# A change to a kernel

A Trainium2 kernel in Tile for eight cores. Each change is traced through the code before it is run; then its result is given, and at the end why.

## The inputs

From the reference program:

~~~python
kernel_name = 'mk_adj_resnorm_d2_adj_128_e95858'
def setup_float32(seed: int = 0):
    np.random.seed(seed)
    _w = jnp.asarray
    def _rec_inputs():
        import jax
        import jax.numpy as jnp
        _gk = jax.random.key(0)
        x = -0.000929 + 1 * jax.random.normal(jax.random.fold_in(_gk, 1), (3327, 128), jnp.float32)
        _w = (1.0 + jnp.arange(3327, dtype=jnp.float32)) ** -0.5
        _w = _w / _w.mean()
        _pij = jnp.clip(0.00480914 * _w[:, None] * _w[None, :], 0.0, 1.0)
        _a = jax.random.uniform(jax.random.fold_in(_gk, 2), (3327, 3327)) < _pij
        _a = jnp.logical_or(_a, jnp.eye(3327, dtype=bool))
        _af = _a.astype(jnp.float32)
        adj = _af
        return x, adj
    x, adj = _rec_inputs()
    def _L0_gnn_setup():
        import jax, jax.numpy as jnp
        import numpy as np
        N = 8192
        D = 128
        EDGE_P = 0.005
        key = jax.random.key(0)
        kx, ka, kb = jax.random.split(key, 3)
        x = jax.random.normal(kx, (N, D), dtype=jnp.float32)
        adj = (jax.random.uniform(ka, (N, N)) < EDGE_P).astype(jnp.float32)
        adj = jnp.maximum(adj, jnp.eye(N, dtype=jnp.float32))
        beta = jax.random.uniform(kb, (1,), dtype=jnp.float32)
        return {'x': x, 'adj': adj, 'beta': beta}
    _L0_gnn_all = _L0_gnn_setup()
    _L0_gnn_in = {k: v for k, v in _L0_gnn_all.items() if k in ('beta', )}
    del _L0_gnn_all
    def _L1_gnn_setup():
        import jax, jax.numpy as jnp
        import numpy as np
        N = 1024
        D = 128
        H = 8
        key = jax.random.key(0)
        ks = jax.random.split(key, 7)
        s = (D * H) ** (-0.5)
        return {'x': jax.random.normal(ks[0], (N, D), dtype=jnp.float32), 'spatial_encoding': jax.random.normal(ks[1], (N, N), dtype=jnp.float32), 'edge_encoding': jax.random.normal(ks[2], (N, N), dtype=jnp.float32), 'Wq': jax.random.normal(ks[3], (D * H, D), dtype=jnp.float32) * s, 'Wk': jax.random.normal(ks[4], (D * H, D), dtype=jnp.float32) * s, 'Wv': jax.random.normal(ks[5], (D * H, D), dtype=jnp.float32) * s, 'Wo': jax.random.normal(ks[6], (D, D * H), dtype=jnp.float32) * s}
    _L1_gnn_all = _L1_gnn_setup()
    _L1_gnn_in = {k: v for k, v in _L1_gnn_all.items() if k in ('Wq', 'Wk', 'Wv', 'Wo', )}
    del _L1_gnn_all
    return {
        "x": x,
        "adj": adj,
        "L0_gnn_beta": _L0_gnn_in["beta"],
        "L1_gnn_Wq": _L1_gnn_in["Wq"],
        "L1_gnn_Wk": _L1_gnn_in["Wk"],
        "L1_gnn_Wv": _L1_gnn_in["Wv"],
        "L1_gnn_Wo": _L1_gnn_in["Wo"],
    }
def setup_inputs():
    return {k: jnp.asarray(v).astype(jnp.bfloat16) for k, v in setup_float32(0).items()}
~~~

## The kernel

This version passes the check below.

~~~python
import concourse.bass as bass
import concourse.tile as tile
from concourse import mybir
from concourse.masks import make_identity
from concourse.kernels.custom_comms.mesh import tile_mesh_allgather_device
N = 3327
NP = 3328
D = 128
H = 8
NT = 26
NBK = 7
BW = 480
WC = [60] * 6 + [56]
XW = NT * 60
HG = 4
GL = 417 * 128
PAD = 144
OTL = PAD + 53376
CH = 416
GROUPS = [list(range(8))]
BF = mybir.dt.bfloat16
F32 = mybir.dt.float32
ACTF = mybir.ActivationFunctionType
ALU = mybir.AluOpType
AX = mybir.AxisListType
PSUM = bass.MemoryType.PSUM
LR = 105
SAFE = 40.0
RT = [(0, 104), (104, 104), (208, 104), (312, 105)]
def input_shard_spec():
    return {}
def kernel(tc, ins, outs):
    nc = tc.nc
    x, adj, beta = ins["x"], ins["adj"], ins["L0_gnn_beta"]
    wq, wk, wv, wo = ins["L1_gnn_Wq"], ins["L1_gnn_Wk"], ins["L1_gnn_Wv"], ins["L1_gnn_Wo"]
    out = outs[0]
    scale = float(D) ** -0.5
    pid = nc.partition_id()
    r416 = pid * 416
    r56 = pid * 56
    row_first = (r416 + 3326) % 3327
    row_last = (r416 + 415) % 3327
    off = 128 - pid * 16
    qkv_d = [nc.dram_tensor(n, [H, GL], BF) for n in ("q_scr", "k_scr", "v_scr")]
    ot_d = nc.dram_tensor("o_scr", [H + 1, OTL], F32)
    shift_d = [nc.dram_tensor(f"shift{g}", [4, NP], BF) for g in range(HG)]
    e_in = [nc.dram_tensor(f"e_own{b}", [128, NT * w], BF) for b, w in enumerate(WC)]
    e_d = [nc.dram_tensor(f"e_all{b}", [8, 128, NT * w], BF) for b, w in enumerate(WC)]
    pools = []
    psum_pools = []
    def mkpool(name, bufs, **kw):
        p = tc.alloc_tile_pool(name=name, bufs=bufs, **kw)
        pools.append(p)
        return p
    persist = mkpool("persist", 1)
    lw = mkpool("lw", 1)
    epool = mkpool("epool", 2)
    qk = mkpool("qk", 2)
    ps_s = tc.alloc_tile_pool(name="ps_s", bufs=2, space=PSUM)
    ps_v = tc.alloc_tile_pool(name="ps_v", bufs=1, space=PSUM)
    pro = tc.alloc_tile_pool(name="pro", bufs=1)
    ident = persist.tile([128, 128], BF, name="ident")
    x1 = persist.tile([128, 4, D], F32, name="x1")
    woT = persist.tile([128, H, D], BF, name="woT")
    fin = persist.tile([128, 4, D], BF, name="fin")
    mhalf = persist.tile([128, 1], F32, name="mhalf")
    eps_l0 = persist.tile([128, 1], F32, name="eps_l0")
    x_nat = persist.tile([128, NT, D], BF, name="x_nat")
    xT = persist.tile([128, NP], BF, name="xT")
    nb = persist.tile([128, NP], F32, name="nb")
    xl = persist.tile([128, 4, D], BF, name="xl")
    xlT = persist.tile([128, 4, 128], BF, name="xlT")
    nl = persist.tile([128, 4], F32, name="nl")
    nl_bg = persist.tile([128, 4], F32, name="nl_bg")
    beta_bc = persist.tile([128, 1], F32, name="beta_bc")
    wT = [persist.tile([128, H, 128], BF, name=f"wT{i}") for i in range(3)]
    bnext = persist.tile([128, D], F32, name="bnext")
    bsend = persist.tile([128, D], F32, name="bsend")
    def load_rows(dst, src, t, eng):
        if t == 0:
            eng.dma_start(out=dst[0:1], in_=src[bass.ds(row_first, 1), :])
            eng.dma_start(out=dst[1:105], in_=src[bass.ds(r416, 104), :])
        elif t < 3:
            eng.dma_start(out=dst[0:105], in_=src[bass.ds(r416 + (104 * t - 1), 105), :])
        else:
            eng.dma_start(out=dst[0:104], in_=src[bass.ds(r416 + 311, 104), :])
            eng.dma_start(out=dst[104:105], in_=src[bass.ds(row_last, 1), :])
    deferred = [False]
    def later(f):
        if deferred[0]:
            return f
        f()
    def ln_a(h, nr):
        st = lw.tile([128, 6], F32, name="ln_st")
        mv = lw.tile([128, 2], F32, name="ln_mv", bufs=2)
        rs = lw.tile([128, 1], F32, name="ln_rs", bufs=2)
        nc.vector.bn_stats(out=st[:nr], in_=h)
        nc.vector.bn_aggr(out=mv[:nr], in_=st[:nr])
        nc.gpsimd.tensor_scalar(out=rs[:nr], in0=mv[:nr, 1:2], scalar1=1e-5, scalar2=None, op0=ALU.add)
        nc.gpsimd.tensor_tensor(out=rs[:nr], in0=rs[:nr], in1=mhalf[:nr], op=ALU.pow)
        return mv, rs
    def ln_b(h, nr, o, ln):
        nc.vector.tensor_scalar(out=o, in0=h, scalar1=ln[0][:nr, 0:1], scalar2=ln[1][:nr], op0=ALU.subtract, op1=ALU.mult)
    def big(name):
        return lw.tile([128, NP], BF, name=name, tag="big", bufs=3)
    def e_rows(b, dst, eng):
        if b < 6:
            eng.dma_start(out=dst[0:60], in_=adj[bass.ds(pid * 60 + BW * b, 60), :])
        else:
            eng.dma_start(out=dst[0:55], in_=adj[bass.ds(r56 + 2880, 55), :])
            eng.dma_start(out=dst[55:56], in_=adj[bass.ds((r56 + 2935) % 3327, 1), :])
    def e_load(b0):
        a = qk.tile([128, NP], BF, name="qT" if b0 == 0 else "kT") if b0 < 4 else big("adj_e") if b0 == 6 else pro.tile([128, NP], BF, name="xsq", tag="xsq")
        nc.gpsimd.memset(a[:, N:NP], 0.0)
        e_rows(b0, a[0:60, 0:N], nc.sync)
        if b0 < 6:
            e_rows(b0 + 1, a[60:120, 0:N], nc.sync)
        return a
    def stile(shape, dt):
        return ps_s.tile(shape, dt, name="s", tag="s")
    def l0_mask_a(adjt, nr, c0, w):
        md = lw.tile([128, CH], F32, name="madd", bufs=2)
        nc.gpsimd.tensor_scalar(out=md[:nr, 0:w], in0=adjt[:nr, c0:c0 + w], scalar1=1e9, scalar2=-1e9,
                                op0=ALU.mult, op1=ALU.add)
        return md
    def l0_mask_b(cs, md, nr, c0, w):
        nc.vector.scalar_tensor_tensor(out=cs[:nr, c0:c0 + w], in0=cs[:nr, c0:c0 + w], scalar=beta_bc[:nr],
                                       in1=md[:nr, 0:w], op0=ALU.mult, op1=ALU.add)
    def l0_softmax(st, nm=8, parts=1, mid=lambda: None):
        nr = st["nr"]
        mx = lw.tile([128, 1], F32, name="mx")
        nc.vector.tensor_reduce(out=mx[:nr], in_=st["mxs"][:nr, 0:nm], op=ALU.max, axis=AX.X, negate=True)
        pr = big("pr")
        nc.gpsimd.memset(pr[:, N:NP], 0.0)
        sm = lw.tile([128, 2], F32, name="sm")
        cuts = [0, N] if parts == 1 else [0, 13 * 128, N]
        for k in range(parts):
            c0, c1 = cuts[k], cuts[k + 1]
            nc.scalar.activation(out=pr[:nr, c0:c1], in_=st["cs"][:nr, c0:c1], func=ACTF.Exp, bias=mx[:nr], scale=1.0,
                                 accum_out=sm[:nr, k:k + 1])
        mid()
        st["pr"], st["sm"] = pr, sm
        if parts == 2:
            st["prT"] = pro.tile([128, NT, 106], BF, name="prT")
        else:
            st["prT"] = lw.tile([128, NP], F32, name="cs")[:].bitcast(BF)[:, 0:NT * 106].rearrange("p (t n) -> p t n", n=106)
    def l0_tr(st, t0, n, mk):
        nr, n = st["nr"], min(n, NT - t0)
        p = mk([128, n, 128], BF)
        for k in range(n):
            nc.tensor.transpose(p[:, k, :nr], st["pr"][:nr, (t0 + k) * 128:(t0 + k + 1) * 128], ident[:nr, :nr])
        return later(lambda: nc.vector.tensor_copy(out=st["prT"][:, t0:t0 + n, :nr], in_=p[:, 0:n, :nr]))
    def l0_pv(st, t, mk, k0, k1):
        nr = st["nr"]
        if k0 == 0:
            st["po"] = mk([128, 128], F32)
        for k in range(k0, k1):
            nc.tensor.matmul(st["po"][:nr], st["prT"][:, k, :nr], x_nat[:, k, :], start=(k == 0), stop=(k == NT - 1))
    def l0_x(st, t):
        nr = st["nr"]
        rv = lw.tile([128, 1], F32, name="rv")
        if t == 0:
            nc.vector.tensor_add(out=st["sm"][:nr, 0:1], in0=st["sm"][:nr, 0:1], in1=st["sm"][:nr, 1:2])
        nc.vector.reciprocal(out=rv[:nr], in_=st["sm"][:nr, 0:1])
        hh = lw.tile([128, D], F32, name="hh")
        nc.vector.scalar_tensor_tensor(out=hh[:nr], in0=st["po"][:nr], scalar=rv[:nr], in1=xl[:nr, t, :],
                                       op0=ALU.mult, op1=ALU.add)
        st["hh"] = hh
        st["ln"] = ln_a(hh[:nr], nr)
    def l0_y(st, t):
        nr = st["nr"]
        x1b = lw.tile([128, D], BF, name="x1b")
        ln_b(st["hh"][:nr], nr, x1b[:nr], st["ln"])
        ln_b(st["hh"][:nr], nr, x1[:nr, t, :], st["ln"])
        st["x1b"] = x1b
    def l0_x1t(st, mk):
        nr = st["nr"]
        p = mk([128, 128], BF)
        nc.tensor.transpose(p[:, :nr], st["x1b"][:nr], ident[:nr, :nr])
        st["x1T"] = lw.tile([128, 128], BF, name="x1T")
        return later(lambda: nc.vector.tensor_copy(out=st["x1T"][:, :nr], in_=p[:, :nr]))
    def l0_qkv(st, t, i, k, mk, use_act):
        nr, i0 = st["nr"], RT[t][0]
        q0 = 0 if t == 0 else 1
        p = mk([128, 512], F32)
        nc.tensor.matmul(p[:nr], st["x1T"][:, :nr], wT[i][:].rearrange("c h m -> c (h m)")[:, k * 512:(k + 1) * 512],
                         start=True, stop=True)
        def out():
            qs = lw.tile([128, 4, 128], BF, name="qs", bufs=6)
            o = qs[:nr].rearrange("p h m -> p (h m)")
            if use_act:
                nc.scalar.copy(out=o, in_=p[:nr])
            else:
                nc.vector.tensor_copy(out=o, in_=p[:nr])
            nc.sync.dma_start(out=qkv_d[i][4 * k:4 * k + 4, (i0 + q0) * 128:(i0 + nr) * 128].rearrange("h (i m) -> i h m", m=128),
                              in_=qs[q0:nr])
        return later(out)
    def e_make(b0, ech, t_from=0, t_to=NT):
        a = adj_e[b0]
        nbk = 2 if b0 < 6 else 1
        w = WC[b0]
        ev = ech[:, 0:nbk * NT * w].rearrange("p (b t c) -> p b t c", b=nbk, c=w)
        for t0 in range(t_from, t_to, 8):
            n = min(8, NT - t0)
            tag = "av" if t0 % 16 == 0 else "misc"
            p = ps_v.tile([128, 8, 128], BF, name=tag, tag=tag)
            for k in range(n):
                nc.tensor.transpose(p[:, k, :nbk * w], a[:nbk * w, (t0 + k) * 128:(t0 + k + 1) * 128], ident[:nbk * w, :nbk * w])
            nc.scalar.activation(out=ev[:, :, t0:t0 + n, :].rearrange("p b t c -> p t b c"),
                                 in_=p[:, 0:n, 0:nbk * w].rearrange("p t (b c) -> p t b c", c=w), func=ACTF.Exp, scale=2.0)
    def e_put(b0, ech, eng):
        w = WC[b0]
        for b in range(max(b0, 1), min(b0 + 2, NBK)):
            eng.dma_start(out=e_in[b][:, :], in_=ech[:, (b - b0) * NT * w:(b - b0 + 1) * NT * w])
    def e_gather(b):
        tile_mesh_allgather_device(tc, e_d[b][:, :, :], e_in[b][:, :], replica_groups=GROUPS)
    def e_fetch(b):
        e = epool.tile([128, 8 * XW], BF, name="E")
        w = WC[b]
        ev = e[:, 0:8 * NT * w]
        nc.sync.dma_start(out=ev.rearrange("p (r f) -> p r f", r=8), in_=e_d[b][:, :, :].rearrange("r p f -> p r f"))
        return ev.rearrange("p (r t c) -> p t r c", r=8, c=w)
    banks = {}
    def misc(shape, dt):
        if "main" not in banks:
            return ps_v.tile(shape, dt, name="misc", tag="misc")
        return banks["main"].tile(shape, dt, name="misc", tag="misc", offset=6 * 2048)
    def alloc_qk():
        qT = qk.tile([128, NP], BF, name="qT")
        kT = qk.tile([128, NP], BF, name="kT")
        vA = qk.tile([128, NT, 80], BF, name="vA")
        nc.gpsimd.memset(qT[:], 0.0)
        nc.gpsimd.memset(kT[:], 1.0)
        nc.gpsimd.memset(vA[:, :, 64:80], 0.0)
        return {"qT": qT, "kT": kT, "vA": vA}
    def memset_v(h):
        h["vT"] = big("vT")
        nc.gpsimd.memset(h["vT"][:, 0:N], 1.0)
        nc.gpsimd.memset(h["vT"][:, N:NP], 0.0)
    def load_qk(h, hg, engs):
        for i, tl in enumerate((h["qT"], h["kT"], h["vT"])):
            for j in range(4):
                d = hg * 4 + j
                eng = engs[3] if i == 2 and j == 3 else engs[i]
                eng.dma_start(out=tl[32 * j:32 * j + 8, 0:N], in_=qkv_d[i][:, bass.ds(off + d * N, N)])
    def load_qk0(i, tl, j, eng):
        eng.dma_start(out=tl[32 * j:32 * j + 8, 0:N], in_=qkv_d[i][:, bass.ds(off + j * N, N)])
    def build_v(h, t0, n, mk):
        n = min(n, NT - t0)
        p = mk([128, n, 128], BF)
        for k in range(n):
            nc.tensor.transpose(p[:, k, :], h["vT"][:, (t0 + k) * 128:(t0 + k + 1) * 128], ident[:])
        return later(lambda: nc.vector.tensor_copy(out=h["vA"][:, t0:t0 + n, 0:64].rearrange("p a (j c) -> p a j c", c=16),
                                                   in_=p[:, 0:n, :].rearrange("p a (j c) -> p a j c", c=32)[:, :, :, 0:16]))
    def l0_tasks(t):
        st = {"nr": LR}
        nr = st["nr"]
        def begin():
            st["cs"] = lw.tile([128, NP], F32, name="cs")
            st["mxs"] = lw.tile([128, 8], F32, name="mxs")
            st["adj"] = big("adj_bg")
            load_rows(st["adj"][:, 0:N], adj, t, nc.gpsimd if t == 1 else nc.sync)
        def chunk(c):
            c0, w = c * CH, min(CH, N - c * CH)
            def start():
                cs = st["cs"]
                nc.vector.tensor_scalar(out=cs[:nr, c0:c0 + w], in0=nb[:nr, c0:c0 + w], scalar1=nl_bg[:nr, t:t + 1],
                                        scalar2=1e-7, op0=ALU.mult, op1=ALU.add)
            def rcp(q0):
                cs, qw = st["cs"], min(104, w - q0)
                if q0 == 0:
                    st["md"] = l0_mask_a(st["adj"], nr, c0, w)
                nc.vector.reciprocal(out=cs[:nr, c0 + q0:c0 + q0 + qw], in_=cs[:nr, c0 + q0:c0 + q0 + qw])
            def mult():
                cs = st["cs"]
                p = misc([128, CH], F32)
                nc.tensor.matmul(p[:nr, 0:w], xlT[:, t, :nr], xT[:, c0:c0 + w], start=True, stop=True)
                return lambda: nc.vector.tensor_mul(out=cs[:nr, c0:c0 + w], in0=p[:nr, 0:w], in1=cs[:nr, c0:c0 + w])
            def mask():
                l0_mask_b(st["cs"], st["md"], nr, c0, w)
            def cmax():
                nc.vector.tensor_reduce(out=st["mxs"][:nr, c:c + 1], in_=st["cs"][:nr, c0:c0 + w], op=ALU.max, axis=AX.X)
            return ([(0.35, start)] + [(0.72, lambda q0=q0: rcp(q0)) for q0 in range(0, w, 104)] +
                    [(0.5, mult, 1), (0.56, mask), (0.5, cmax)])
        tasks = [(0.1, begin)]
        for c in range(8):
            tasks += chunk(c)
        tasks += [(1.0, lambda: l0_softmax(st))]
        tasks += [(1.0, lambda t0=t0: l0_tr(st, t0, 4, misc), 1) for t0 in range(0, NT, 4)]
        tasks += [(0.5, lambda k0=k0: l0_pv(st, t, misc, k0, min(k0 + 4, NT)), 1) for k0 in range(0, NT, 4)]
        tasks += [(0.9, lambda: l0_x(st, t)), (0.8, lambda: l0_y(st, t)), (1.0, lambda: l0_x1t(st, misc), 1)]
        tasks += [(1.0, lambda i=i, k=k: l0_qkv(st, t, i, k, misc, False), 2) for k in range(2) for i in range(3)]
        return tasks
    def bound_squares():
        for i in range(2):
            nc.gpsimd.tensor_mul(out=w2[i][:], in0=wn[i][:], in1=wn[i][:])
    def bound_rows():
        for i in range(2):
            nc.vector.tensor_reduce(out=rsum[:, 8 * i:8 * i + 8], in_=w2[i][:], op=ALU.add, axis=AX.X)
    def score_bound():
        nc.vector.tensor_reduce(out=mwb[:], in_=rsum[:].rearrange("p (i b) -> p i b", i=2), op=ALU.max, axis=AX.X)
        p = misc([1, 2, 128], BF)
        for i in range(2):
            nc.tensor.transpose(p[:, i, :], mwb[:, i:i + 1], ident[:])
        mx2 = pro.tile([1, 2], F32, name="mx2")
        nc.vector.tensor_reduce(out=mx2[:], in_=p[:], op=ALU.max, axis=AX.X)
        fl = persist.tile([1, 1], mybir.dt.int32, name="flag")
        nc.vector.tensor_mul(out=mx2[:, 0:1], in0=mx2[:, 0:1], in1=mx2[:, 1:2])
        nc.vector.tensor_scalar(out=fl[:], in0=mx2[:, 0:1], scalar1=(SAFE / (H * D ** 0.5)) ** 2, scalar2=None, op0=ALU.is_gt)
        return fl
    def row_shift(h, hg):
        d0 = hg * 4
        def rows(n0):
            qn = lw.tile([128, 128], BF, name="f_q")
            for j in range(4):
                nc.sync.dma_start(out=qn[32 * j:32 * j + 8], in_=qkv_d[0][:, bass.ds(off + ((d0 + j) * N + n0), 128)])
            mxs = lw.tile([128, 4, 8], F32, name="f_mx")
            for c in range(8):
                w = min(CH, N - c * CH)
                a = lw.tile([128, CH], BF, name="f_adj")
                nc.sync.dma_start(out=a[:, 0:w], in_=adj[bass.ds(n0, 128), c * CH:c * CH + w])
                a2 = lw.tile([128, CH], F32, name="madd", bufs=2)
                nc.vector.tensor_scalar(out=a2[:, 0:w], in0=a[:, 0:w], scalar1=2.0, scalar2=None, op0=ALU.mult)
                for j in range(4):
                    p = misc([128, 512], F32)
                    nc.tensor.matmul(p[:, 0:w], qn[32 * j:32 * j + 8, :], h["kT"][32 * j:32 * j + 8, c * CH:c * CH + w],
                                     start=True, stop=True)
                    sc = lw.tile([128, CH], F32, name="madd", bufs=2)
                    nc.vector.scalar_tensor_tensor(out=sc[:, 0:w], in0=p[:, 0:w], scalar=scale, in1=a2[:, 0:w],
                                                   op0=ALU.mult, op1=ALU.add)
                    nc.vector.tensor_reduce(out=mxs[:, j, c:c + 1], in_=sc[:, 0:w], op=ALU.max, axis=AX.X)
            mx = lw.tile([128, 4], F32, name="f_m")
            nc.vector.tensor_reduce(out=mx[:], in_=mxs[:], op=ALU.max, axis=AX.X)
            mb = lw.tile([128, 4], BF, name="f_mb")
            nc.vector.tensor_scalar(out=mb[:], in0=mx[:], scalar1=-1.0 / scale, scalar2=None, op0=ALU.mult)
            p = misc([4, 128], BF)
            nc.tensor.transpose(p[:], mb[:], ident[:])
            mt = lw.tile([4, 128], BF, name="f_t")
            nc.vector.tensor_copy(out=mt[:], in_=p[:])
            nc.sync.dma_start(out=shift_d[hg][:, bass.ds(n0, 128)], in_=mt[:])
        with tc.If(flag != 0):
            with tc.For_i(0, 25 * 128, 128) as n0:
                rows(n0)
            rows(N - 128)
            for j in range(4):
                nc.sync.dma_start(out=h["qT"][32 * j + 8:32 * j + 9, 0:N], in_=shift_d[hg][j:j + 1, 0:N])
    prologue = tc.manual_schedule()
    prologue.__enter__()
    nc.scalar.preload_act_table_set("sqrt_and_others")
    nc.vector.memset(x_nat[:, NT - 1, :], 0.0)
    nc.vector.memset(xl[:], 0.0)
    ones_bf = pro.tile([128, 128], BF, name="ones_bf")
    nc.vector.memset(ones_bf[:], 1.0)
    nc.sync.dma_start(out=x_nat[:, 0:13, :], in_=x[0:1664, :].rearrange("(t p) c -> p t c", p=128))
    nc.scalar.dma_start(out=x_nat[:, 13:25, :], in_=x[1664:3200, :].rearrange("(t p) c -> p t c", p=128))
    nc.sync.dma_start(out=x_nat[0:127, 25, :], in_=x[3200:3327, :])
    load_rows(xl[:, 0, :], x, 0, nc.scalar)
    beta_sb = pro.tile([1, 1], BF, name="beta_sb")
    nc.scalar.dma_start(out=beta_sb[:], in_=beta[:].unsqueeze(0))
    make_identity(nc, ident[:])
    adj_e = {0: e_load(0)}
    adj_l0 = big("adj_l0")
    load_rows(adj_l0[:, 0:N], adj, 0, nc.scalar)
    nc.gpsimd.memset(mhalf[:], -0.5)
    nc.gpsimd.memset(eps_l0[:], 1e-7)
    half = persist.tile([128, 1], F32, name="half")
    nc.gpsimd.memset(half[:], 0.5)
    for t in range(1, 4):
        load_rows(xl[:, t, :], x, t, nc.gpsimd)
    adj_e[2] = e_load(2)
    wn = []
    for i, wsrc in enumerate((wq, wk, wv)):
        wt = pro.tile([128, 8, D], BF, name=f"w_nat{i}")
        nc.sync.dma_start(out=wt[:], in_=wsrc[:, :].rearrange("(b p) c -> p b c", p=128))
        wn.append(wt)
    wo_nat = pro.tile([128, 1024], BF, name="wo_nat")
    nc.sync.dma_start(out=wo_nat[:], in_=wo[:, :])
    md0 = epool.tile([128, 8 * XW], BF, name="E")[:, 0:2 * NP].bitcast(F32)
    for c0 in range(0, N, 3 * CH):
        w3 = min(3 * CH, N - c0)
        nc.gpsimd.tensor_scalar(out=md0[:LR, c0:c0 + w3], in0=adj_l0[:LR, c0:c0 + w3], scalar1=1e9, scalar2=-1e9,
                                op0=ALU.mult, op1=ALU.add)
    xsq = pro.tile([128, NP], BF, name="xsq", tag="xsq")
    for t0 in (0, 13):
        p = stile([128, 13, 128], BF)
        for k in range(13):
            nc.tensor.transpose(p[:, k, :], x_nat[:, t0 + k, :], ident[:])
        src = p[:].rearrange("p a b -> p (a b)")
        nc.vector.tensor_copy(out=xT[:, t0 * 128:(t0 + 13) * 128], in_=src)
        nc.scalar.activation(out=xsq[:, t0 * 128:(t0 + 13) * 128], in_=src, func=ACTF.Square)
    nl2 = persist.tile([128, 4], F32, name="nl2")
    sqj = pro.tile([128, 128], F32, name="sqj")
    def local_norms(t0, t1):
        for t in range(t0, t1):
            nc.scalar.activation(out=sqj[:], in_=xl[:, t, :], func=ACTF.Square, accum_out=nl2[:, t:t + 1])
    def local_pow(t0, t1):
        nc.gpsimd.tensor_tensor(out=nl[:, t0:t1], in0=nl2[:, t0:t1], in1=half[:].to_broadcast([128, t1 - t0]), op=ALU.pow)
    def local_t(t0, t1):
        p = misc([128, t1 - t0, 128], BF)
        for t in range(t0, t1):
            nc.tensor.transpose(p[:, t - t0, :], xl[:, t, :], ident[:])
        nc.vector.tensor_copy(out=xlT[:, t0:t1, :], in_=p[:])
    local_norms(0, 1)
    local_pow(0, 1)
    hd = alloc_qk()
    w2 = [pro.tile([128, 8, D], BF, name=f"w2{i}") for i in range(2)]
    rsum = pro.tile([128, 16], F32, name="rsum")
    mwb = pro.tile([128, 2], BF, name="mwb")
    local_t(0, 1)
    for c0 in range(0, NP, 1536):
        w = min(1536, NP - c0)
        p = stile([128, 3, 512], F32)
        for k in range(0, w, 512):
            ww = min(512, w - k)
            nc.tensor.matmul(p[:, k // 512, 0:ww], ones_bf[:], xsq[:, c0 + k:c0 + k + ww], start=True, stop=True)
        nc.scalar.activation(out=nb[:, c0:c0 + w], in_=p[:].rearrange("p a b -> p (a b)")[:, 0:w], func=ACTF.Sqrt)
    nc.scalar.preload_act_table_set("natural_log_exp_and_others")
    adj_e[4] = e_load(4)
    pb = misc([128, 1], F32)
    nc.tensor.matmul(pb[:], ones_bf[0:1, :], beta_sb[:], start=True, stop=True)
    nc.vector.tensor_copy(out=beta_bc[:], in_=pb[:])
    nr = LR
    cs0 = lw.tile([128, NP], F32, name="cs")
    st0 = {"nr": LR, "cs": cs0, "mxs": lw.tile([128, 8], F32, name="mxs")}
    for c0 in range(0, N, 3 * CH):
        w3 = min(3 * CH, N - c0)
        nc.scalar.activation(out=cs0[:nr, c0:c0 + w3], in_=nb[:nr, c0:c0 + w3], func=ACTF.Ln, scale=nl[:nr, 0:1], bias=eps_l0[:nr])
        nc.scalar.activation(out=cs0[:nr, c0:c0 + w3], in_=cs0[:nr, c0:c0 + w3], func=ACTF.Exp, scale=-1.0)
    def scores0(ci):
        c0 = ci * 3 * CH
        w3 = min(3 * CH, N - c0)
        p = stile([128, 3, 512], F32)
        for k in range(0, w3, CH):
            ww = min(CH, w3 - k)
            nc.tensor.matmul(p[:nr, k // CH, 0:ww], xlT[:, 0, :nr], xT[:, c0 + k:c0 + k + ww], start=True, stop=True)
        for k in range(0, w3, CH):
            ww = min(CH, w3 - k)
            nc.vector.scalar_tensor_tensor(out=cs0[:nr, c0 + k:c0 + k + ww], in0=p[:nr, k // CH, 0:ww], scalar=beta_bc[:nr],
                                           in1=cs0[:nr, c0 + k:c0 + k + ww], op0=ALU.mult, op1=ALU.mult)
        eng = nc.gpsimd if ci < 2 else nc.vector
        eng.tensor_tensor(out=cs0[:nr, c0:c0 + w3], in0=cs0[:nr, c0:c0 + w3], in1=md0[:nr, c0:c0 + w3], op=ALU.add)
    def max0(ci):
        c0 = ci * 3 * CH
        w3 = min(3 * CH, N - c0)
        nc.vector.tensor_reduce(out=st0["mxs"][:nr, ci:ci + 1], in_=cs0[:nr, c0:c0 + w3], op=ALU.max, axis=AX.X)
    def weight_t(i, tag, copy):
        p = ps_v.tile([128, 8, 128], BF, name=tag, tag=tag)
        for b in range(8):
            nc.tensor.transpose(p[:, b, :], wn[i][:, b, :], ident[:])
        copy(out=wT[i][:].rearrange("c h m -> c m h"), in_=p[:].rearrange("c b (q h) -> c (b q) h", h=H))
    scores0(0)
    scores0(1)
    scores0(2)
    own0, own2 = [pro.tile([128, 2 * XW], BF, name=f"ech{b}") for b in (0, 2)]
    late = epool.tile([128, 8 * XW], BF, name="E")
    own4, own6 = late[:, 0:2 * XW], late[:, 2 * XW:3 * XW]
    e_make(0, own0)
    e_put(0, own0, nc.sync)
    max0(0)
    max0(2)
    max0(1)
    e0 = epool.tile([128, 8 * XW], BF, name="E")
    tile_mesh_allgather_device(tc, e0[:].rearrange("p (r f) -> p r f", r=8), own0[:, 0:XW], "R p f -> S p R f",
                               replica_groups=GROUPS)
    e_cur = e0[:].rearrange("p (r t c) -> p t r c", r=8, c=60)
    local_norms(1, 4)
    e_make(2, own2, 0, 16)
    def mid0():
        weight_t(0, "av", nc.vector.tensor_copy)
        weight_t(1, "misc", nc.vector.tensor_copy)
    def av_bank(shape, dt):
        return ps_v.tile(shape, dt, name="av", tag="av")
    l0_softmax(st0, 3, 2, mid0)
    adj_e[6] = e_load(6)
    bound_squares()
    local_pow(1, 4)
    memset_v(hd)
    l0_tr(st0, 0, 13, stile)
    l0_tr(st0, 13, 13, stile)
    weight_t(2, "misc", nc.scalar.copy)
    l0_pv(st0, 0, av_bank, 0, NT)
    bound_rows()
    e_make(2, own2, 16, NT)
    e_put(2, own2, nc.sync)
    l0_x(st0, 0)
    l0_y(st0, 0)
    l0_x1t(st0, stile)
    mks = [stile, stile, misc, av_bank]
    for i in range(3):
        for k in range(2):
            l0_qkv(st0, 0, i, k, mks[(2 * i + k) % 4], k == 0)
    for j in range(4):
        load_qk0(0, hd["qT"], j, nc.sync if j < 2 else nc.gpsimd)
        load_qk0(1, hd["kT"], j, nc.sync if j < 2 else nc.gpsimd)
    for j in range(4):
        load_qk0(2, hd["vT"], j, nc.gpsimd)
    fl0 = score_bound()
    p = stile([128, 3, 128], BF)
    for t in range(1, 4):
        nc.tensor.transpose(p[:, t - 1, :], xl[:, t, :], ident[:])
    nc.vector.tensor_copy(out=xlT[:, 1:4, :], in_=p[:])
    e_make(4, own4)
    p = stile([128, 8, 128], BF)
    for h in range(H):
        nc.tensor.transpose(p[:, h, :], wo_nat[:].rearrange("o (m h) -> o h m", h=H)[:, h, :], ident[:])
    nc.vector.tensor_copy(out=woT[:], in_=p[:])
    nc.vector.tensor_copy(out=nl_bg[:], in_=nl[:])
    e_make(6, own6)
    e_put(4, own4, nc.gpsimd)
    e_put(6, own6, nc.gpsimd)
    bg_first = l0_tasks(1)
    bg_first.pop(0)[1]()
    flag = nc.values_load(fl0[0:1, 0:1], min_val=0, max_val=1)
    row_shift(hd, 0)
    nc.gpsimd.memset(fin[:], 0.0)
    nc.gpsimd.memset(bnext[:], 0.0)
    nc.gpsimd.memset(bsend[:], 0.0)
    zpad = pro.tile([H + 1, PAD], F32, name="zpad")
    nc.gpsimd.memset(zpad[:], 1.0)
    nc.gpsimd.memset(zpad[0:H], 0.0)
    nc.gpsimd.dma_start(out=ot_d[:, 0:PAD], in_=zpad[:])
    nc.gpsimd.dma_start(out=ot_d[:, PAD + 16 * N:OTL], in_=zpad[:])
    e_gather(1)
    nc.gpsimd.dma_start(out=e_d[0][:, :, :].rearrange("r p f -> p r f"), in_=e0[:].rearrange("p (r f) -> p r f", r=8))
    heads = {0: hd}
    prologue.__exit__(None, None, None)
    pro.release()
    ps_v.release()
    ps_s.release()
    ps_m = mkpool("ps_m", 1, space=PSUM, reuse_waits="tile")
    banks["main"] = ps_m
    work = mkpool("work", 5, reuse_waits="tile")
    small = mkpool("small", 1, reuse_waits="tile")
    def finish_tasks(t):
        i0, nr = RT[t]
        st = {}
        def load():
            st["orow"] = big("orow")[:].bitcast(F32)[:, 0:(H + 1) * 128].rearrange("p (h m) -> p h m", m=128)
            nc.sync.dma_start(out=st["orow"][:nr],
                              in_=ot_d[:, bass.ds(PAD - off + i0 * 128, nr * 128)].rearrange("h (i m) -> i h m", m=128))
        def recip():
            st["rec"] = small.tile([128, 128], F32, name="rec")
            nc.vector.reciprocal(out=st["rec"][:nr], in_=st["orow"][:nr, H, :])
        def norm(h0):
            if h0 == 0:
                st["on"] = small.tile([128, H, 128], BF, name="on")
            nc.vector.tensor_mul(out=st["on"][:nr, h0:h0 + 4], in0=st["orow"][:nr, h0:h0 + 4, :],
                                 in1=st["rec"][:nr].unsqueeze(1).to_broadcast([nr, 4, 128]))
        def trans(h0):
            if h0 == 0:
                st["tr"] = misc([128, 8, 128], BF)
                st["oT"] = small.tile([128, H, 128], BF, name="oT")
            p = st["tr"]
            for h in range(h0, h0 + 4):
                nc.tensor.transpose(p[:, h, :nr], st["on"][:nr, h, :], ident[:nr, :nr])
            if h0:
                return later(lambda: nc.vector.tensor_copy(out=st["oT"][:, :, :nr], in_=p[:, :, :nr]))
        def proj(h0):
            if h0 == 0:
                st["py"] = misc([128, D], F32)
            py = st["py"]
            for h in range(h0, h0 + 4):
                nc.tensor.matmul(py[:nr], st["oT"][:, h, :nr], woT[:, h, :], start=(h == 0), stop=(h == H - 1))
            def add():
                hh = st["hh"] = small.tile([128, D], F32, name="hh2")
                if t == 0:
                    nc.vector.tensor_copy(out=bsend[0:1, :], in_=py[0:1])
                nc.vector.tensor_add(out=hh[:nr], in0=py[:nr], in1=x1[:nr, t, :])
                st["ln"] = ln_a(hh[:nr], nr)
            if h0:
                return later(add)
        def done():
            ln_b(st["hh"][:nr], nr, fin[:nr, t, :], st["ln"])
        def swap():
            bevery = big("bevery")[:].bitcast(F32)[:, 0:8 * D].rearrange("p (r c) -> p r c", r=8)
            tile_mesh_allgather_device(tc, bevery, bsend[:], "R p f -> S p R f", replica_groups=GROUPS)
            nc.gpsimd.dma_start(out=bnext[104:105, :], in_=bevery[0:1, bass.ds((pid + 1) % 8, 1), :])
        if t == 3:
            nc.vector.tensor_add(out=x1[:nr, 3, :], in0=x1[:nr, 3, :], in1=bnext[:nr])
        tasks = [(1.0, load), (1.5, lambda: None), (0.87, recip), (0.6, lambda: norm(0)), (0.6, lambda: norm(4)), (0.5, lambda: trans(0), 1), (1.0, lambda: trans(4), 1), (0.5, lambda: proj(0), 1), (1.0, lambda: proj(4), 1), (0.4, done)]
        return tasks + [(0.3, swap)] if t == 0 else tasks
    def store_rows(ts):
        nt = len(ts)
        every = big("every")[:, 0:8 * nt * D]
        tile_mesh_allgather_device(tc, every.rearrange("p (r f) -> p r f", r=8),
                                   fin[:, ts[0]:ts[0] + nt, :].rearrange("p a b -> p (a b)"),
                                   "R p f -> S p R f", replica_groups=GROUPS)
        ev = every.rearrange("p (r t c) -> p r t c", r=8, c=D)
        o7 = out[0:2912, :].rearrange("(r i) o -> i r o", i=416)
        for k, t in enumerate(ts):
            i0, nr = RT[t]
            p0 = 1 if t == 0 else 0
            g0 = i0 + p0 - 1
            eng = nc.sync
            eng.dma_start(out=o7[g0:g0 + nr - p0], in_=ev[p0:nr, 0:7, k, :])
            nr7 = nr if t < 3 else 104
            (eng if nt > 1 else nc.scalar).dma_start(out=out[2912 + g0:2912 + g0 + nr7 - p0, :], in_=ev[p0:nr7, 7, k, :])
    paired = []
    for t0 in range(0, 24, 3):
        for j in range(4):
            paired.append([(t0 + q, (j + q) % 4) for q in range(3)])
    paired += [[(24, 0), (24, 1), (24, 2)], [(25, 0), (25, 1), (25, 2)], [(24, 3), (25, 3)]]
    order = [(t, j) for t in range(NT) for j in range(4)]
    alone = [[], []]
    for k in range(2):
        c = 0
        while c < len(order):
            n = (4, 3)[(len(alone[k]) + k) % 2]
            alone[k].append(order[c:c + n])
            c += n
    NPAIR = len(order)
    NG = len(paired)
    def marks(groups):
        seq = [p for g in groups for p in g]
        heads_at = [[i for i, p in enumerate(seq) if p[1] == j] for j in range(4)]
        return [(i == heads_at[p[1]][0], i == heads_at[p[1]][-1]) for i, p in enumerate(seq)]
    marks_of = {id(g): marks(g) for g in (paired, alone[0], alone[1])}
    units = [(hg, b) for hg in range(HG) for b in range(NBK)]
    pend = []
    def emit_av(item, av):
        hg, b, pr, pairs, base, mk = item
        vA = heads[hg]["vA"]
        for k, (t, j) in enumerate(pairs):
            nc.tensor.matmul(av[32 * j:32 * j + 32, 0:8 * WC[b]], vA[:, t, 16 * j:16 * j + 32], pr[:, k, :],
                             start=mk[base + k][0], stop=mk[base + k][1])
        if base + len(pairs) == NPAIR:
            osb = small.tile([128, BW], F32, name="osb", bufs=2)
            nw = min(BW, N - b * BW)
            nc.vector.tensor_copy(out=osb[:, 0:nw], in_=av[:, 0:nw])
            for j in range(4):
                c0 = PAD + (hg * 4 + j) * N + b * BW
                eng = nc.sync if j % 2 else nc.scalar if (hg, b) == (HG - 1, NBK - 1) else nc.gpsimd
                eng.dma_start(out=ot_d[:, c0:c0 + nw], in_=osb[32 * j:32 * j + 9, 0:nw])
    deferred[0] = True
    with tc.manual_schedule(engines={mybir.EngineType.PE, mybir.EngineType.DVE}):
        held = []
        purse, rest, wait = [0.0, 0.0], [0], [0]
        def side(tasks, steps):
            purse[:] = [0.0, sum(t[0] for t in tasks) / steps]
            return tasks
        def run(tasks):
            purse[0] += purse[1]
            rest[0] -= 1
            if held:
                held.pop()()
                rest[0] = 1 if last else wait[0]
            elif rest[0] > 0:
                pass
            elif tasks and purse[0] >= tasks[0][0] and (last or gi % 2 == 1 or len(tasks[0]) == 2):
                c, task, *slow = tasks.pop(0)
                wait[0] = slow[0] if slow else 0
                purse[0] -= c
                r = task()
                if r:
                    held.append(r)
        bg = []
        av, turn = None, 0
        for ui, (hg, b) in enumerate(units):
            w = 8 * WC[b]
            if b == 0:
                fl = finish_tasks(hg - 1) if hg > 0 else []
                if hg == 3:
                    bg = side([(1.5, lambda: None)] + fl + [(1.0, lambda: store_rows([0, 1, 2]))], 30)
                else:
                    first = fl + l0_tasks(hg + 1) if hg else [(0.5, lambda: (build_v(hd, 0, 4, misc)(), None)[1])] + [(0.5, lambda t0=t0: build_v(hd, t0, 4, misc), 2) for t0 in range(4, NT, 4)] + bg_first
                    bg = side(([(1.5, lambda: None)] if hg else []) + first, 6 * NG - 20)
            e_next = None
            if hg == 0 and b + 2 < NBK:
                e_gather(b + 2)
            h = heads[hg]
            last = hg + 1 < HG and b == NBK - 1
            base = gi = phase = 0
            groups = paired if bg or held or last else alone[turn]
            for pairs in groups:
                if gi == 2 and ui + 1 < len(units):
                    e_next = e_fetch(units[ui + 1][1])
                n = len(pairs)
                nbank, off_b = (3, 3) if groups is paired else (4 - turn, 4)
                s = ps_m.tile([128, nbank, 512], F32, name=f"score{turn}_{off_b}", offset=off_b * 2048 * turn)
                turn = 1 - turn
                for k, (t, j) in enumerate(pairs):
                    nc.tensor.matmul(s[:, k, 0:w], h["kT"][32 * j:32 * j + 9, t * 128:(t + 1) * 128],
                                     h["qT"][32 * j:32 * j + 9, b * BW:b * BW + w], start=True, stop=True)
                if gi == 1:
                    while pend and pend[0][:2] != (hg, b):
                        emit_av(pend.pop(0), av)
                elif gi % 2 == 1:
                    if gi == 3:
                        av = ps_m.tile([128, 512], F32, name="av", tag="av", offset=7 * 2048)
                    while len(pend) > 1:
                        emit_av(pend.pop(0), av)
                pe = work.tile([128, 4, BW], BF, name="pe", bufs=3)
                nc.scalar.activation(out=pe[:, 0:n, 0:w], in_=s[:, 0:n, 0:w], func=ACTF.Exp, scale=scale)
                pm = work.tile([128, 4, BW], BF, name="pm")
                k0 = 0
                while k0 < n:
                    t = pairs[k0][0]
                    same = [k for k in range(k0, n) if pairs[k][0] == t]
                    if len(same) > 1 or k0 == n - 1:
                        k1 = k0 + len(same)
                        ev = e_cur[:, t].unsqueeze(1).to_broadcast([128, k1 - k0, 8, w // 8])
                    else:
                        k1 = k0 + 1
                        while k1 < n and pairs[k1][0] == pairs[k1 - 1][0] + 1:
                            k1 += 1
                        k1 = n if k1 == n and n > 2 and groups is paired or k1 == n and pairs[-1][0] - t == n - 1 - k0 else k0 + 1
                        ev = e_cur[:, t:t + k1 - k0]
                    def cut(tl):
                        return tl[:, k0:k1, 0:w].rearrange("p t (r c) -> p t r c", r=8)
                    nc.vector.tensor_mul(out=cut(pm), in0=cut(pe), in1=ev)
                    k0 = k1
                pend.append((hg, b, pm[:, :, 0:w], pairs, base, marks_of[id(groups)]))
                base += n
                gi += 1
                run(bg)
                if last and phase == 0 and not bg and not held:
                    heads[hg + 1] = alloc_qk()
                    memset_v(heads[hg + 1])
                    load_qk(heads[hg + 1], hg + 1, (nc.sync, nc.gpsimd, nc.sync, nc.gpsimd))
                    phase = gi
                elif last and phase and gi == phase + 7:
                    row_shift(heads[hg + 1], hg + 1)
                    bg = side([(0.5, lambda t0=t0: build_v(heads[units[ui + 1][0]], t0, 4, misc)) for t0 in range(0, NT, 4)],
                              NG - gi - 4)
            if last:
                assert phase and gi > phase + 14 and not bg and not held, (gi, phase, len(bg))
            e_cur = e_next
        while pend:
            emit_av(pend.pop(0), av)
        deferred[0] = False
        for t in finish_tasks(3):
            t[1]()
    store_rows([3])
    for pool in reversed(pools):
        pool.release()
~~~

## The check

Each version is built for the chip and then run in the instruction-level simulator with its race detector on. The run must end, and the outputs must be finite and agree with the reference within bounds. A version can fail by a data race, a semaphore race, a deadlock, NaN or inf, wrong values, a read of memory that it has not written, or a refusal by the build. The simulator fills memory that was never written with NaN and refuses most reads of bytes that still belong to an earlier tile. Tile gives a tile its slot at its first write; tiles of one tag take their slots in the order in which the code first writes them, while other ready work may be reordered; a deadlock over slots is found when the kernel is built.

## Change 1, to the kernel above

~~~diff
--- before.py
+++ after.py
@@ -281,14 +281,14 @@
             def cmax():
                 nc.vector.tensor_reduce(out=st["mxs"][:nr, c:c + 1], in_=st["cs"][:nr, c0:c0 + w], op=ALU.max, axis=AX.X)
             return ([(0.35, start)] + [(0.72, lambda q0=q0: rcp(q0)) for q0 in range(0, w, 104)] +
-                    [(0.5, mult, 1), (0.56, mask), (0.5, cmax)])
+                    [(0.5, mult, 2), (0.56, mask), (0.5, cmax)])
         tasks = [(0.1, begin)]
         for c in range(8):
             tasks += chunk(c)
         tasks += [(1.0, lambda: l0_softmax(st))]
-        tasks += [(1.0, lambda t0=t0: l0_tr(st, t0, 4, misc), 1) for t0 in range(0, NT, 4)]
+        tasks += [(1.0, lambda t0=t0: l0_tr(st, t0, 4, misc), 2) for t0 in range(0, NT, 4)]
         tasks += [(0.5, lambda k0=k0: l0_pv(st, t, misc, k0, min(k0 + 4, NT)), 1) for k0 in range(0, NT, 4)]
-        tasks += [(0.9, lambda: l0_x(st, t)), (0.8, lambda: l0_y(st, t)), (1.0, lambda: l0_x1t(st, misc), 1)]
+        tasks += [(0.9, lambda: l0_x(st, t)), (0.8, lambda: l0_y(st, t)), (1.0, lambda: l0_x1t(st, misc), 2)]
         tasks += [(1.0, lambda i=i, k=k: l0_qkv(st, t, i, k, misc, False), 2) for k in range(2) for i in range(3)]
         return tasks
     def bound_squares():
@@ -577,7 +577,7 @@
             nc.gpsimd.dma_start(out=bnext[104:105, :], in_=bevery[0:1, bass.ds((pid + 1) % 8, 1), :])
         if t == 3:
             nc.vector.tensor_add(out=x1[:nr, 3, :], in0=x1[:nr, 3, :], in1=bnext[:nr])
-        tasks = [(1.0, load), (1.5, lambda: None), (0.87, recip), (0.6, lambda: norm(0)), (0.6, lambda: norm(4)), (0.5, lambda: trans(0), 1), (1.0, lambda: trans(4), 1), (0.5, lambda: proj(0), 1), (1.0, lambda: proj(4), 1), (0.4, done)]
+        tasks = [(1.0, load), (0.8, lambda: None), (0.8, lambda: None), (0.87, recip), (0.6, lambda: norm(0)), (0.6, lambda: norm(4)), (0.5, lambda: trans(0), 1), (1.0, lambda: trans(4), 2), (0.5, lambda: proj(0), 1), (1.0, lambda: proj(4), 2), (0.4, done)]
         return tasks + [(0.3, swap)] if t == 0 else tasks
     def store_rows(ts):
         nt = len(ts)
@@ -639,7 +639,7 @@
             purse[:] = [0.0, sum(t[0] for t in tasks) / steps]
             return tasks
         def run(tasks):
-            purse[0] += purse[1]
+            purse[0] = min(purse[0] + purse[1], 1.1)
             rest[0] -= 1
             if held:
                 held.pop()()
@@ -660,10 +660,13 @@
             if b == 0:
                 fl = finish_tasks(hg - 1) if hg > 0 else []
                 if hg == 3:
-                    bg = side([(1.5, lambda: None)] + fl + [(1.0, lambda: store_rows([0, 1, 2]))], 30)
+                    bg = side([(1.0, lambda: None)] + fl + [(1.0, lambda: store_rows([0, 1, 2]))], 30)
                 else:
-                    first = fl + l0_tasks(hg + 1) if hg else [(0.5, lambda: (build_v(hd, 0, 4, misc)(), None)[1])] + [(0.5, lambda t0=t0: build_v(hd, t0, 4, misc), 2) for t0 in range(4, NT, 4)] + bg_first
-                    bg = side(([(1.5, lambda: None)] if hg else []) + first, 6 * NG - 20)
+                    first = fl + l0_tasks(hg + 1) if hg else [(0.5, lambda: (build_v(hd, 0, 4, misc)(), None)[1])] + [(0.3, lambda t0=t0: build_v(hd, t0, 4, misc), 1) for t0 in range(4, NT, 4)] + bg_first
+                    if hg == 0:
+                        for k in range(5):
+                            first.insert(2 + 2 * k, first.pop(7 + k))
+                    bg = side(([(1.0, lambda: None)] if hg else []) + first, 6 * NG - 36)
             e_next = None
             if hg == 0 and b + 2 < NBK:
                 e_gather(b + 2)
~~~

### Trace

1. The hunks, in order.
 - `l0_tasks`: `mult`, `l0_tr` and `l0_x1t` change their wait field from 1 to 2. All take the `misc` tile at PSUM bank 6.
 - `finish_tasks`: the 1.5 no-op becomes two of 0.8; `trans(4)` and `proj(4)` get wait 2.
 - `run`: the purse is capped at 1.1.
 - hg 3: the leading no-op becomes 1.0.
 - hg 0: `build_v` costs 0.3 with wait 1, five tasks are moved among the builds, the leading no-op is 1.0, and steps go from `6 * NG - 20` to `6 * NG - 36`.

2. Can the cap starve a task? A task needs `purse[0] >= tasks[0][0]`. The greatest cost left is 1.0 (`load`, `l0_softmax`, `l0_tr`, `l0_qkv`, `store_rows`, `trans(4)`), and no 1.5 remains. 1.0 is below 1.1, so every task can start.

3. Does the reorder keep chunk 0 in order? `begin` was popped, so indices 0-6 are the builds b0, b4..b24, and 7-14 are start, four rcp (w = 416), mult, mask, cmax. k=0 pops 7 (start) to 2. k=1 pops 8 (rcp 0) to 4. k=2, 3, 4 pop 9, 10, 11 to 6, 8, 10. Result: b0, b4, start, b8, rcp0, b12, rcp1, b16, rcp2, b20, rcp3, b24, mult. Start precedes all rcp, rcp0 creates `st["md"]`, and mult follows all four. `cs` and `adj` come from `begin`, already called in the prologue. None of the moved tasks takes `misc`, so bank 6 still goes build by build and then to mult.

4. Is `vA` written before `emit_av` reads it in hg 0, unit 0? The list sums to 2.3 + 58.52 = 60.82; NG = 35, steps 174, rate 0.3495. In this list a PE task other than b0 has three fields and starts only at odd gi; its copy, if it has one, is popped one run later. Run 1: 0.35. Run 2: b0, copied at once. Run 3: b4, copy at 4. Run 5: start. Run 7: b8, copy 8. Run 9: rcp0. Run 11: b12, copy 12. Then b16 copies at 16, b20 at 20, b24 at 24.
 Reads: before the increment, odd gi from 3 emits all but the last pending group, after gi runs. Group 0 (t 0-2) goes out at gi 3, after run 2. Group 4 (t 3-5) at gi 7, needing copy 4. Group 8 (t 6-8) at 11, needing 8. Group 16 (t 12-14) at 19, needing 12. Group 20 (t 15-17) at 23, needing 16. Group 24 (t 18-20) at 27, needing 20. Group 32 goes out at the end, needing 24. Every copy is issued before its reader.

5. Can slower pacing break `assert phase and gi > phase + 14 and not bg and not held`? A wait of 2 makes back-to-back PE tasks 4 runs apart, and the cap discards purse meanwhile, so the count has to be run.
 hg 0: mult of chunk 0 at run 25, cmax at 29; later chunks take 14 or 15 runs. The last cmax is in unit 3 at gi 25, softmax at 27, `l0_tr` from 31 to unit 4 gi 19, seven `l0_pv` from 23 to 35. In unit 5, x1t falls at 7 and qkv at 11, 15, 19, 23, 27, 31, with the last copy at 32. The list is empty before unit 6, so phase = 1.

6. hg 1 is the longest: 1.0 + 8.37 + 58.62 = 67.99, rate 0.391. Unit 0: no-op at 3, load at 6, no-ops at 8 and 10, recip 13, norms 14 and 16, trans 17 and 21, proj 25 and 27, done 30, swap 31, begin 32, start 33. Unit 1: cmax of chunk 0 at 9 with 0.43 left, chunk 1 at 23 with 0.43 left, so chunks cost 13 or 14 runs. Chunk 7 ends in unit 3 at gi 35. Unit 4: softmax 2, `l0_tr` at 5, 9, ..., 29, `l0_pv` from 33. Unit 5: last pv at 9, l0_x 10, l0_y 12, x1t 15, qkv at 19, 23, 27, 31, 35. One qkv spills into unit 6: it starts at gi 3 and pops at 4. Phase = 4.

7. From phase 4, `row_shift` comes at gi 11 and seven builds share 35 - 11 - 4 = 20 steps: rate 0.175, starts near 14, 17, 20, 23, 26, 29 and 31 or 32, last copy by 33. At the check gi = 35 > 18 and both lists are empty. Seven builds need about 14 runs, so a phase near 10 would still fit. hg 2 sums to 67.69 with no swap, rate 0.389, and its thresholds fall on the same runs, so its phase is no later than a run or so from 4.

8. Does the earlier `load` read `ot_d` before the previous head group's stores are issued? At gi 1 before the increment, `while pend and pend[0][:2] != (hg, b)` issues all of them, ahead of run 2. The shortest no-op of 1.0 runs at 3 and `load` at 6, also in hg 3 (10.07 / 30 = 0.336: runs 3 and 6). Slab 0 ends at most 104*128 - 16 = 13296 past PAD, inside hg 0's 4 * 3327 = 13308 columns. Tile orders load after store by the traced access.

9. Bank 6 with the longer waits: `held` blocks any new task until its copy is issued, and wait 2 only lengthens the gap. `l0_pv` holds `po` until l0_x reads it, and only then does x1t take the bank. In the manual PE and DVE orders each copy stands after its matmul and before the next tile there, so no cycle forms. `madd` and `big` tiles are first written in the same relative order as before.

10. hg 3 has no deadline from the assertion; its list has only to end before its last unit does. If its list runs into unit 1, `paired if bg or held or last` keeps three-bank scores there, and `alone[turn]` serves either turn afterwards. Shapes, operands and space are unchanged.

11. The riskiest points are `vA` reads in unit 0 and the assertion in unit 6 of hg 1. The first is closed by the copies at runs 2, 4, ..., 24, each ahead of its group; the second by phase 4 against a limit near 10. The forecast is a pass, with residual doubt in the hand-run pacing.

Verdict before the run: it passes the check (chance of passing: 90 in 100).

### Result

The version passed the check.

## Why change 1 passed

A near version read memory that it had not written, or went out of bounds:

~~~text
concourse.bass_interp.WorkerFailure: Worker process crashed during simulation: 1 (exit code 1), 2 (exit code 1), 3 (exit code 1), 4 (exit code 1), 5 (exit code 1), 7 (exit code 1)
Worker 1 raised RuntimeError: Attempt to read data for sbuf tensor vA_229 (id: 41) accessed memory that's uninitialized
(The other workers' errors are in this exception's `raised`, and on stderr.)
~~~

From that version to this one:

~~~diff
--- before.py
+++ after.py
@@ -663,9 +663,8 @@
                     bg = side([(1.0, lambda: None)] + fl + [(1.0, lambda: store_rows([0, 1, 2]))], 30)
                 else:
-                    first = fl + l0_tasks(hg + 1) if hg else [(0.5, lambda: (build_v(hd, 0, 4, misc)(), None)[1])] + [(0.5, lambda t0=t0: build_v(hd, t0, 4, misc), 1) for t0 in range(4, NT, 4)] + bg_first
+                    first = fl + l0_tasks(hg + 1) if hg else [(0.5, lambda: (build_v(hd, 0, 4, misc)(), None)[1])] + [(0.3, lambda t0=t0: build_v(hd, t0, 4, misc), 1) for t0 in range(4, NT, 4)] + bg_first
                     if hg == 0:
                         for k in range(5):
-                            first.insert(2 + 3 * k, first.pop(7 + 2 * k))
-                            first.insert(3 + 3 * k, first.pop(8 + 2 * k))
+                            first.insert(2 + 2 * k, first.pop(7 + k))
                     bg = side(([(1.0, lambda: None)] if hg else []) + first, 6 * NG - 36)
             e_next = None
~~~

The tight spot is `vA` in head group 0, unit 0: each `build_v` copy must be written in program order before `emit_av` reads its tiles. In that unit's order, at odd `gi` from 3 all pending groups but the last are emitted after `gi` runs. The printed code decides it: the read needs an earlier write, and `manual_schedule` lists PE and DVE.

From b4 on, the passing list alternates one moved task with each build, at 0.3. With 60.82/174 per run and the 1.1 cap, copies fall at runs 2, 4, 8, 12, 16, 20, 24. Group 20, `(15,0),(16,1),(17,2)`, is emitted at gi 23, after the copy of tiles 16-19 at run 16.

The near version put two moved tasks between builds, at 0.5 (rate 62.02/174). Its order holds rcp1, rcp2, b12, rcp3, mult, b16. By the code's arithmetic copies fall at 2, 4, 10, 16; mult runs at 19, its copy at 20, its wait of 2 holds until 22, so b16 starts at 23 and copies at 24. Group 20 reads tile 16 before that. `alloc_qk` zeroes only columns 64:80, so columns 0:64 are unwritten. The message says just that of a `vA` tensor, `vA_229`; the lines that differ act only under `if hg == 0` and on head group 0's list, whose `vA` is `hd["vA"]`. It does not name the index `t` that was read.

On a chip. No chip run of this version is shown, and a pass in the simulator leaves that open.

The trace in hindsight. The forecast was right. Step 4 decided it: recounted, the copies at 2, 4, 8, 12, 16, 20 and 24 precede their first readers, groups 0, 4, 8, 16, 20, 24 and 32. Step 7 has one false phrase: "its thresholds fall on the same runs". Head group 2 has no swap, so `begin` falls at 31 and `start` at 32, against 32 and 33; both reach the first `cmax` at unit 1 gi 9, so phase 4 stands. Step 1 also errs where it lists a leading no-op of 1.0 under hg 0: `if hg else []` gives head group 0 none, as the sum in step 4 has it; that no-op stands in head groups 1 and 2, and the new step count holds for head groups 0 to 2. The pass settles the `assert` of steps 5 to 7, which the build evaluates.

To carry over. When interleaving or repricing paced tasks, recount the run at which each producer's copy is issued, including caps and wait fields, against the group that first reads it.
